# A change to a kernel

A Trainium2 kernel in raw Bass for eight cores. Each change is traced through the code before it is run; then its result is given, and at the end why.

## The inputs

From the reference program:

~~~python
kernel_name = 'mk_decoder_postln_d2_seqx_r8_44b737'
~~~

The reference program's inputs, by name, type and shape, before any split over the cores:

~~~text
x: float32 [32, 64, 256]
ctx_1024: float32 [32, 64, 128]
mask_BxS2_bf1: bool [32, 64]
L0_attn_Wq: float32 [256, 256]
L0_attn_Wk: float32 [16, 256]
L0_attn_Wv: float32 [16, 256]
L0_attn_Wo: float32 [256, 256]
L0_xattn_Wq: float32 [256, 2048]
L0_xattn_Wk: float32 [128, 2048]
L0_xattn_Wv: float32 [128, 2048]
L0_xattn_Wo: float32 [2048, 256]
L0_xattn_gq: float32 [128]
L0_xattn_gk: float32 [128]
L0_ffn_w_gate: int8 [256, 1024]
L0_ffn_w_up: int8 [256, 1024]
L0_ffn_w_down: int8 [1024, 256]
L0_ffn_s_gate: float32 [1024]
L0_ffn_s_up: float32 [1024]
L0_ffn_s_down: float32 [256]
L1_attn_Wq_c: float32 [256, 64]
L1_attn_Wq_up: float32 [64, 2048]
L1_attn_Wk: float32 [256, 128]
L1_attn_Wv: float32 [256, 128]
L1_attn_W_comp: float32 [4096, 128]
L1_attn_q_norm_w: float32 [128]
L1_attn_k_norm_w: float32 [128]
L1_attn_sink: float32 [16]
L1_attn_Wg: float32 [4, 512, 256]
L1_attn_Wo: float32 [1024, 256]
L1_xattn_Wq: float32 [256, 2048]
L1_xattn_Wk: float32 [128, 1024]
L1_xattn_Wv: float32 [128, 1024]
L1_xattn_Wo: float32 [2048, 256]
L1_ffn_wq_gate: int32 [704, 256]
L1_ffn_s_gate: float32 [704]
L1_ffn_wq_up: int32 [704, 256]
L1_ffn_s_up: float32 [704]
L1_ffn_wq_down: int32 [256, 704]
L1_ffn_s_down: float32 [256]
~~~

## The kernel

This version passes the check below. Parts that the changes do not touch are left out, as marked.

~~~python
from contextlib import ExitStack
import concourse.bass as bass
from concourse import mybir
F32 = mybir.dt.float32
BF16 = mybir.dt.bfloat16
F32R = mybir.dt.float32r
I32 = mybir.dt.int32
I8 = mybir.dt.int8
U8 = mybir.dt.uint8
ALU = mybir.AluOpType
ACT = mybir.ActivationFunctionType
AX = mybir.AxisListType
NCORES = 8
P = 128
B, T, D = 32, 64, 256
CB = B // NCORES
CN = CB * T
NT = CN // P
KD = D // P
H, HD = 16, 128
NP = H // 2
NU = H // 4
KV = 8
NB = 4
W1 = T + NB
NEG = -1e30
LN_EPS = 1e-5
FF0 = 1024 // P
FF1_SIZES = [128] * 5 + [64]
FF1N = 704
FF1P = 6 * P
KEY_BANK = {("kt0", 2): 4, ("kt0", 3): 5, ("kt0", 6): 4, ("kt0", 7): 5}
def step_order():
    both = (0, 1)
    turned0, valued0 = (lambda p: [("vt0", p)] if p < NP else []), (lambda p: [("v0", p, j) for j in both])
    early = [("k0", i) for i in range(8)] + turned0(0) + turned0(1)
    for p in range(NP - 1):
        early += valued0(p) + turned0(p + 2)
    early += [("kt0", 0), ("kt0", 1)] + valued0(NP - 1)
    turned1, valued1 = (lambda g: [("vt1", g)]), (lambda g: [("v1", p, j) for p in (2 * g, 2 * g + 1) for j in both])
# ... lines 41 to 52 stand in the diff
        at[name] = (n, b, uses[b])
    return steps, at
STEPS, STEP_AT = step_order()
LAST_V1 = {b: max((n for n in STEPS if n[0] == "v1" and STEP_AT[n][1] == b), key=STEPS.index) for b in (0, 1, 7)}
class Order:
    def __init__(self, eng, sem):
        self.eng, self.sem, self.n = eng, sem, 0
    def count(self, ins):
        ins.then_inc(self.sem, 1)
        self.n += 1
        return self.n
    def then(self, ins):
        self.eng.wait_ge(self.sem, self.count(ins))
def build(nc, a, out):
    ctx = ExitStack()
    step_no = {name: n for name, (n, _, _) in STEP_AT.items()}
    with ctx:
# ... lines 70 to 77 left out
        def view(region, at, *shape):
# ... lines 79 to 81 left out
            v = region[:, at:at + n]
# ... lines 83 to 94 left out
        X = sb("X", [P, NT, D])
# ... lines 96 to 98 left out
        Y = sb("Y", [P, NT, D])
# ... lines 100 to 128 left out
        ps = ctx.enter_context(nc.psum_tensor("ps", [P, 8, 512], F32))
# ... lines 130 to 133 left out
        sd0, sd1, sinkB = view(late, 300, D), view(late, 556, D), view(late, 812, H)
# ... lines 135 to 139 left out
        xk_w, xv_w, xo_w = view(S1, 0, H * HD), view(S1, 2048, H, HD), view(S1, 4096, H, D)
        x1v_w, x1o_w, x1k_w, up_w = view(S1, 0, KV, HD), view(S1, 1024, H, D), view(S1, 5120, KV, HD), view(S1, 6144, NU, 4, P)
        f1_f32, f1_tail = view(S1, 0, 4096), view(S1, 4096, D)
        xq_w = x1q_w = view(S2, 0, KD, H * HD)
        x1q_lo = view(S2r, 0, KD, H * HD)
        VO = S3[:].rearrange("p (q b n) -> p q b n", b=CB, n=D)
        kT0, comp_w, kT1 = view(S4, 0, H, CN), view(S4, 0, 16 * KD, HD), view(S4, 0, KV, CN)
        kraw, qT = view(S5, 0, NT, H, HD), view(S5, 0, H, CN)
        a0q_w, rot0, a0o_w = view(S6, 0, 2 * KD, D), view(S6, 1024, 2, D), view(S6, 1536, KD, D)
        k0T, q0T, v0bd = view(S6, 2048, CN), view(S6, 2304, 2, CN), view(S6, 2816, CB, 32)
        kbd, e0 = view(S6, 2944, CB, 8 * T), view(S6, 4992, 2, 8 * T)
        wg_w, wo_w = view(S6, 0, H, D), view(S6, 4096, 8, D)
        f1d = [view(S6r, 0, 6, D), view(S6r, 6 * D, 6, D)]
        W0 = S7r
        f0g_w, f0u_w, f0d_w = view(W0, 0, KD, 1024), view(W0, 2048, KD, 1024), view(W0, 4096, FF0, D)
        f1g = [view(S7r, 2 * KD * FF1P * s, KD, FF1P) for s in range(2)]
        f1u = [view(S7r, 2 * KD * FF1P * s + KD * FF1P, KD, FF1P) for s in range(2)]
        qcT, keysT, vals = view(S7, 0, CN), view(S7, 256, CB, W1), view(S7, 528, CB, HD)
        l1t1, l1t2, l1k = (view(S7, 1040 + CN * j, CN) for j in range(3))
        rotA, rotB = view(S7, 1808, 2, 2 * CN), view(S7, 2832, 2, 2 * CN)
        keysS = view(S7, 5136, CB, W1)
        x1q_hi = view(S7r, 1040, KD, H * HD)
        ckv, ckt, kwB = view(S7, 3856, HD)[0:16], view(S7, 3984, HD)[0:16], view(S7, 4112, HD)[0:16]
        cq_w, k1_w, v1_w = view(small, 0, KD, 64), view(small, 128, KD, HD), view(small, 384, KD, HD)
        raw0 = view(HL, 0, 1536).bitcast(I32)
        SQ = view(OT, 0, 2, 4, CN)
        SQ1 = OT[:].rearrange("p (s i a m) -> p s i a m", s=2, i=2, a=2)
        silu_b = view(OT, 0, 2, CN)
        OTu = OT[:].rearrange("p (s t h m) -> p s t h m", s=2, t=NT, h=4)
        rrows = [view(VT[:].rearrange("p a b -> p (a b)"), 0, CN)] * 2 + [view(PT, 0, CN)]
        PT0, OT0 = view(PT, 0, 512), view(PT, 512, 2, P)
        PTx = PT[:].rearrange("p (s q t m) -> p s q t m", s=2, q=2, t=NT)
        PTl = PT[:].rearrange("p (q t l m) -> p q t l m", q=2, t=NT, l=2)
        E64 = Eflat[:, 0:2 * 8 * T].rearrange("p (r g k) -> p r g k", r=2, k=T)
        E = Eflat[:].rearrange("p (r g k) -> p r g k", r=2, k=W1)
# ... lines 175 to 184 stand in the diff
                                    "x1q", "f1", "ck", "out"))
        d_xk, d_xo = [sem(f"d_xk{i}") for i in range(2)], [sem(f"d_xo{i}") for i in range(2)]
        v_own, a_own, g_own = sem("v_own"), sem("a_own"), sem("g_own")
        const_v, const_g, const_a = sem("const_v"), sem("const_g"), sem("const_a")
        step_mm, step_free = sem("step_mm"), {b: sem(f"step_free{b}") for b in (0, 1, 3, 4, 5, 7)}
        xt_psum, xt_ready = sem("xt_psum"), sem("xt_ready")
        y_done, y_read, ln_var, ln_log, ln_std, ln_done = (sem(n) for n in ("y_done", "y_read", "ln_var", "ln_log", "ln_std", "ln_done"))
        a0_w, a0_qmm, a0_kmm, a0_vmm, a0_q, a0_k, a0_vbd, a0_kbd = (
            sem("a0_" + n) for n in ("w", "qmm", "kmm", "vmm", "q", "k", "vbd", "kbd"))
        k_sq, k_red, k_ln, k_rs, k_norm = (sem("k_" + n) for n in ("sq", "red", "ln", "rs", "norm"))
        q_sq, q_sum, r_ln, r_row, r_T, r_rq = (sem(n) for n in ("q_sq", "q_sum", "r_ln", "r_row", "r_T", "r_rq"))
        rope_done, plain_done, rot_read = sem("rope_done"), sem("plain_done"), sem("rot_read")
        f0_cvt, f1_cvt, f1_hi, f1_int = (sem(n) for n in ("f0_cvt", "f1_cvt", "f1_hi", "f1_int"))
        q1_whi, q1_wlo, q1_xhi, q1_xlo = (sem("q1_" + n) for n in ("whi", "wlo", "xhi", "xlo"))
        g_mm, g_cp = sem("g_mm"), sem("g_cp")
        f_xhi, f_xlo, f_mm, f_silu, f_hid, f_hhi, f_hlo, f_down = (
            [sem(f"f{i}_{n}") for i in range(2)] for n in ("xhi", "xlo", "mm", "silu", "hid", "hhi", "hlo", "down"))
        (l_qcmm, l_qc, l_kmm, l_kcp, l_ckmm, l_cksum, l_ksq, l_ksum, l_kln, l_krs, l_keys, l_ckss, l_ckln, l_ckrs, l_ckv, l_ckT) = (
# ... lines 203 to 206 left out
        def unit(n, *more):
            U = Unit()
# ... lines 209 to 214 left out
        U4, _ = unit("xa1")
# ... lines 216 to 219 left out
        def bank(i, n=512):
            return ps[:, i, 0:n]
        def step_bank(*step):
            return STEP_AT[step][1]
        def wait_copied(eng, *step):
            _, b, use = STEP_AT[step]
            eng.wait_ge(step_free[b], use)
        Yp = ps[:, 6, :].rearrange("p (t n) -> p t n", n=D)
        block = ctx.enter_context(nc.Block())
        @block.sync
        def _(sp):
            def load(dst, src, s):
                sp.dma_start(dst, src).then_inc(s, 16)
# ... lines 233 to 259 left out
            for b in range(CB):
                sp.dma_start(vals[T:W1, b, :], ckv[NB * b:NB * b + NB, :]).then_inc(d_ck, 16)
            sp.wait_ge(step_mm, step_no["v1", NP - 1, 1] + 1)
            raw1 = f1_f32.bitcast(I32)
            load(raw1, a["f1"], d_f1)
            load(f1_tail[0:64].bitcast(I32), a["f1_tail"], d_f1)
# ... lines 266 to 271 left out
        def _(g):
# ... lines 273 to 278 left out
            for i, rows in ((0, slice(0, 64)), (1, slice(64, P))):
# ... lines 280 to 293 left out
            g.wait_ge(d_f0, 16)
            for c in range(N_F0):
                cut = slice(768 * c, 768 * c + 768)
                g.tensor_copy(W0[:, cut], raw0.bitcast(I8)[:, cut]).then_inc(f0_cvt, 1)
            g.wait_ge(k_rs, 1)
            for i in range(8):
                t, q = i % 2, i // 2
                raw = kraw[:, t, 4 * q:4 * q + 4, :]
                g.tensor_tensor(raw, raw, krs0[:, t, 4 * q:4 * q + 4].unsqueeze(2).broadcast_to([P, 4, HD]),
                                ALU.mult).then_inc(k_norm, 1)
            for c in range(NU):
                cut = slice(512 * c, 512 * c + 512)
                g.wait_ge(q1_whi, c + 1)
                g.tensor_tensor(x1q_lo[:, :, cut], x1q_w[:, :, cut], x1q_hi[:, :, cut].bitcast(F32), ALU.subtract).then_inc(q1_wlo, 1)
# ... lines 308 to 317 stand in the diff
                    g.tensor_tensor(lo, src, hi, ALU.subtract).then_inc(f1_cvt, 1)
            for w in f1g + f1u:
                g.tensor_scalar(w[:, :, FF1N:FF1P], ones[:].rearrange("p (k n) -> p k n", k=KD), 0.0, None, ALU.mult).then_inc(f1_cvt, 1)
        @block.tensor
        def _(pe):
            mm = pe.matmul
            issued = []
            def step(*name):
                n = len(issued)
                assert STEPS[n] == name, (STEPS[n], name)
                issued.append(name)
                _, b, use = STEP_AT[name]
                if use >= 2:
                    pe.wait_ge(step_free[b], use - 1)
# ... lines 332 to 338 left out
            def cross_keys0(i):
# ... lines 340 to 345 left out
                mm(bank(b), ctxT[:, t * P:(t + 1) * P], xk_w[:, q * 512:(q + 1) * 512], start=True, stop=True).then_inc(step_mm, 1)
# ... lines 347 to 358 left out
            def values_out(vo, p, half, o_w, slot, shared):
                b = step(vo, p, half)
                wait_copied(pe, "vt" + vo[1], slot)
                for j in range(2):
                    for l in range(2):
                        s = 2 * half + j
                        x = VT[:, slot % 2, (p % 2 if shared else l) * CN + s * T:(p % 2 if shared else l) * CN + (s + 1) * T]
                        last = mm(ps[64 * l:64 * l + 64, b, j * D:(j + 1) * D], x, o_w[:, 2 * p + l, :], start=True, stop=True,
                                  skip_group_check=True)
                last.then_inc(step_mm, 1)
# ... lines 369 to 373 left out
            def values0(p):
                if p % 4 == 0:
                    pe.wait_ge(d_xo[p // 4], 16)
                for half in range(2):
                    values_out("v0", p, half, xo_w, p, False)
                turned0(p + 2)
            def turned1(gr):
                if gr == 0:
                    pe.wait_ge(d_x1, 16)
                values_turned("vt1", gr, x1v_w)
            def values1_pair(p):
                for half in range(2):
                    values_out("v1", p, half, x1o_w, p // 2, True)
            def keys1(i):
                b = step("k1", i)
                for l in range(2):
                    last = mm(ps[:, b, l * CN:(l + 1) * CN], x1k_w[:, 2 * i + l, :], ctxT, start=True, stop=True, skip_group_check=True)
                last.then_inc(step_mm, 1)
# ... lines 392 to 406 left out
            def turned_sums(u):
                wait_copied(pe, "qr", u)
                wait_copied(pe, "qn", u)
                if u == 0:
                    pe.wait_ge(const_g, 7)
                    pe.wait_ge(y_read, 4)
                for i in range(2):
                    for a in range(2):
                        last = mm(ps[32 * a:32 * a + 32, scale_bank(2), 0:CN], picks[:, i, 3 - u:35 - u], SQ1[:, u % 2, i, a, :],
                                  start=u == 0 and i == 0, stop=u == NU - 1 and i == 1, skip_group_check=True)
                last.then_inc(q_sum, 1)
# ... lines 418 to 423 left out
            def score(U, u, b, w, keys, masked=False):
                if masked:
                    mm(bank(b), identb[:], vmaskb[:].rearrange("p q t l k -> p (q t l k)"), start=True, stop=False, skip_group_check=True)
# ... lines 427 to 446 left out
            def weigh_pairs(U, L, u):
                pe.wait_ge(U.pt_ready, u + 1)
                if u == 0:
                    pe.wait_ge(y_read, L + 1)
                for q in range(2):
                    for t in range(NT):
                        for j in range(2):
                            last = mm(ps[64 * j:64 * j + 64, 6, t * D:(t + 1) * D], PTx[:, u % 2, q, t, j * T:(j + 1) * T],
                                      VO[:, 2 * u + q, 2 * t + j, :], start=u == 0 and q == 0 and t == 0, stop=u == NU - 1 and q == 1,
                                      skip_group_check=True)
                last.then_inc(y_done if u == NU - 1 else U.o_done, 1)
# ... lines 458 to 467 left out
            def score0(u):
# ... lines 469 to 476 left out
                mm(bank(4 + u % 2), identb[:], causalb[:].rearrange("p h k -> p (h k)"), start=True, stop=False, skip_group_check=True)
# ... lines 478 to 556 left out
            weigh_pairs(U1, 1, 0)
            turned1(0)
            turned1(1)
            for u in range(2, NU):
                turn_pairs(U1, u)
                weigh_pairs(U1, 1, u - 1)
            weigh_pairs(U1, 1, NU - 1)
            values1_pair(0)
            values_out("v1", 1, 0, x1o_w, 0, True)
            transposes(2)
            values_out("v1", 1, 1, x1o_w, 0, True)
            def ffn(i, weights):
                L = (2, 5)[i]
# ... lines 570 to 574 left out
                for j in range(nj + 2):
                    if j < nj:
                        if j >= 2:
                            pe.wait_ge(f_hid[i], j - 1)
                        for n, (w, x) in enumerate(gu):
# ... lines 580 to 586 left out
                    if j >= 2:
# ... lines 588 to 591 left out
                        for n, (h, w) in enumerate(downs):
# ... lines 593 to 601 left out
            turned1(2)
            values1_pair(2)
            values_out("v1", 3, 0, x1o_w, 1, True)
            transposes(3)
            values_out("v1", 3, 1, x1o_w, 1, True)
# ... lines 607 to 636 left out
            def values3():
                at = step("va", 0)
                for b in range(CB):
                    for k in range(KD):
                        last = mm(ps[0:64, at, b * P:(b + 1) * P], XT[:, k, b * T:(b + 1) * T], v1_w[:, k, :], start=k == 0, stop=k == 1,
                                  skip_group_check=True)
                last.then_inc(step_mm, 1)
# ... lines 644 to 654 left out
                if u == 1:
                    pe.wait_ge(l_kcp, 1)
                for a in range(2):
                    last = mm(ps[:, qn, a * CN:(a + 1) * CN], up_w[0:64, u, 2 + a, :], qcT[0:64, :], start=True, stop=True, skip_group_check=True)
                last.then_inc(step_mm, 1)
            compressed()
            pe.wait_ge(l_qc, 1)
            pe.wait_ge(d_up, 16)
            rope_pair(0)
            plain(0)
            pe.wait_ge(l_ksq, 1)
            mm(ps[:, 2, 0:CN], ones[:], l1k, start=True, stop=True).then_inc(l_ksum, 1)
            rope_pair(1)
            plain(1)
            turned_sums(0)
            rope_pair(2)
            plain(2)
            pe.wait_ge(l_ckv, 1)
            pe.transpose(ps[:, 2, CN:CN + 16], ckv, ident[0:16, 0:16]).then_inc(l_ckT, 1)
            turned_sums(1)
# ... lines 675 to 683 stand in the diff
                pe.wait_ge(U3.ot_a, u + 1)
                if u == 0:
                    pe.wait_ge(d_l1o, 16)
                    pe.wait_ge(r_rq, 3)
                    wait_copied(pe, *LAST_V1[7])
                else:
                    pe.wait_ge(g_cp, u)
                for half in range(KD):
                    for h in range(4):
                        last = mm(ps[:, 7, half * CN:(half + 1) * CN], wg_w[:, 4 * u + h, half * P:(half + 1) * P], OTu[:, u % 2, :, h, :],
                                  start=h == 0, stop=h == 3, skip_group_check=True)
                last.then_inc(g_mm, 1)
            def project(u):
                pe.wait_ge(g_cp, u + 1)
                if u == 0:
                    pe.wait_ge(y_read, 4)
                for half in range(KD):
                    for t in range(NT):
# ... lines 702 to 712 stand in the diff
                    for t in range(NT):
                        for l in range(2):
# ... lines 715 to 721 stand in the diff
                pe.wait_ge(U3.pt_ready, u + 1)
# ... lines 723 to 730 stand in the diff
                        last = mm(o, vals[0:W1, 2 * t + j, :], PTl[0:W1, :, t, :, j * T:(j + 1) * T], start=True, stop=True,
                                  skip_group_check=True)
                last.then_inc(U3.v_done, 1)
                if u + 2 < NU:
                    score3(u + 2)
# ... lines 736 to 743 stand in the diff
                for i in (2 * u, 2 * u + 1):
                    wait_copied(pe, "q1", i)
                if u >= 2:
                    pe.wait_ge(U4.s_free, u - 1)
                score(U4, u, 4 + u % 2, T, lambda h, s: kT1[:, h // 2, s * T:(s + 1) * T], masked=True)
            for i in range(NP):
                b = step("q1", i)
                if i == 0:
                    pe.wait_ge(q1_xhi, 1)
                pe.wait_ge(q1_whi, i // 2 + 1)
                pe.wait_ge(q1_wlo, i // 2 + 1)
                for l in range(2):
                    h = 2 * i + l
                    for n, (w, x) in enumerate(((x1q_hi, x_hi), (x1q_lo, x_hi), (x1q_hi, x_lo))):
                        if x is x_lo and h == 0:
                            pe.wait_ge(q1_xlo, 1)
                        for k in range(KD):
                            last = mm(ps[:, b, l * CN:(l + 1) * CN], w[:, k, h * HD:(h + 1) * HD], x[:, k, :], start=n == 0 and k == 0,
                                      stop=n == 2 and k == 1, skip_group_check=True)
                last.then_inc(step_mm, 1)
                if i == 2:
                    score4(0)
                if i == 4:
                    score4(1)
                if i == 6:
                    turn_pairs(U4, 0)
# ... lines 770 to 778 stand in the diff
            transposes(5)
            pe.wait_ge(f1_hi, 4)
            pe.wait_ge(f1_cvt, 12)
            ffn(1, [(f1g[s], f1u[s], f1d[s]) for s in range(2)])
            assert len(issued) == len(STEPS)
        @block.scalar
        def _(act):
            act_ = act.activation
            def step_copy(dst, step):
                n, b, _ = STEP_AT[step]
                act.wait_ge(step_mm, n + 1)
                act_(dst, bank(b), ACT.Copy).then_inc(step_free[b], 1)
            def xt_copy(n):
                act.wait_ge(xt_psum, n)
                act_(XT.rearrange("p k n -> p (k n)"), bank(7), ACT.Copy).then_inc(xt_ready, 1)
# ... lines 794 to 798 left out
            def values_copy(vo, p, half):
                step_copy(VO[:, p, 2 * half:2 * half + 2, :].rearrange("p b n -> p (b n)"), (vo, p, half))
# ... lines 801 to 816 left out
            act_(q0T.rearrange("p a n -> p (a n)"), bank(5), ACT.Copy).then_inc(a0_q, 1)
# ... lines 818 to 823 left out
            for u in range(4):
# ... lines 825 to 827 left out
                act_(PT0, bank(3), ACT.Copy).then_inc(U0.pt_ready, 1)
                for p in (2 * u, 2 * u + 1):
                    if p < NP - 1:
                        values_copy("v0", p, 1)
# ... lines 832 to 840 left out
            def turned_keys(i):
                n, b, _ = STEP_AT["kt0", i]
                act.wait_ge(step_mm, n + 1)
                act_(kT0[:, 2 * i:2 * i + 2, :].rearrange("p h n -> p (h n)"), bank(b), ACT.Copy, scale=gqk_c).then_inc(step_free[b], 1)
# ... lines 845 to 848 left out
            values_copy("v0", NP - 1, 1)
# ... lines 850 to 861 left out
            def turned_pairs(U, u):
# ... lines 863 to 865 left out
                act_(PTx[:, u % 2].rearrange("p q t m -> p (q t m)"), bank(2 + u % 2), ACT.Copy).then_inc(U.pt_ready, 1)
            def turned1(gr):
                step_copy(VT[:, gr % 2, :], ("vt1", gr))
# ... lines 869 to 877 left out
            act_(SQ[:, 1, 2:4, :].rearrange("p h n -> p (h n)"), bank(last_b), ACT.Square).then_inc(q_sq, 1)
# ... lines 879 to 884 left out
            turned1(0)
            turned1(1)
# ... lines 887 to 889 left out
            values_copy("v1", 0, 0)
            ln_rstd(1)
            values_copy("v1", 0, 1)
            def ffn(i, sg, xt_no, L):
# ... lines 894 to 898 left out
                act_(x_hi.rearrange("p k n -> p (k n)"), bank(7), ACT.Copy).then_inc(f_xhi[i], 1)
                if i == 0:
                    values_copy("v1", 1, 1)
                for j in range(nj + 1):
# ... lines 903 to 908 left out
                    if j >= 1:
# ... lines 910 to 913 left out
                        act_(h_hi[0:m, (j - 1) % 2, :], silu_b[0:m, (j - 1) % 2, :], ACT.Copy).then_inc(f_hhi[i], 1)
                act.preload_act_table_set("natural_log_exp_and_others")
            ffn(0, sg0, 2, 2)
            turned1(2)
            values_copy("v1", 2, 0)
            ln_rstd(2)
            values_copy("v1", 2, 1)
            xt_copy(3)
            values_copy("v1", 3, 1)
            act.wait_ge(l_qcmm, 1)
            act_(qcT, ps[:, 2, 0:CN], ACT.Copy).then_inc(l_qc, 1)
            def plain_copy(u):
                n, b, _ = STEP_AT["qn", u]
                act.wait_ge(step_mm, n + 1)
                for q, rows in ((0, slice(64, P)), (1, slice(0, 64))):
                    h = 4 * u + 2 * q
                    act_(qT[rows, h:h + 2, :].rearrange("p h n -> p (h n)"), ps[rows, b, :], ACT.Copy).then_inc(plain_done, 1)
                if u >= 2:
                    act.wait_ge(q_sum, NU + u - 1)
                act_(SQ1[:, u % 2, 1].rearrange("p a m -> p (a m)"), bank(b), ACT.Square).then_inc(step_free[b], 1)
            def turned_squares(u):
                _, b, _ = STEP_AT["qr", u]
                act.wait_ge(rot_read, u + 1)
                act_(SQ1[:, u % 2, 0].rearrange("p a m -> p (a m)"), bank(b), ACT.Square).then_inc(step_free[b], 1)
# ... lines 938 to 943 stand in the diff
            act_(cks[:, 1:2], cks[:, 0:1], ACT.Ln, scale=1.0 / HD, bias=eps6[0:16]).then_inc(l_ckln, 1)
            act.wait_ge(l_ckln, 1)
            act_(cks[:, 2:3], cks[:, 1:2], ACT.Exp, scale=-0.5).then_inc(l_ckrs, 1)
            act.wait_ge(const_v, 3)
            act_(sinkexp8[:], sinkexp8[:], ACT.Exp).then_inc(const_a, 1)
            act.wait_ge(l_ksum, 1)
# ... lines 950 to 965 stand in the diff
                act.wait_ge(U3.tanh, u + 1)
                for q in range(2):
                    for l in range(2):
# ... lines 969 to 991 stand in the diff
                act_(OTu[:, u % 2, 1].rearrange("p h m -> p (h m)"), bank(1), ACT.Copy).then_inc(U3.ot_a, 1)
                if u + 2 < NU:
                    exp3(u + 2)
                if u == 0:
                    act.wait_ge(d_x1q, 16)
                    act.wait_ge(rope_done, NP)
                    act.wait_ge(d_ck, 16 * CB)
                cut = slice(512 * u, 512 * u + 512)
                act_(x1q_hi[:, :, cut], x1q_w[:, :, cut], ACT.Copy).then_inc(q1_whi, 1)
                if u == 2:
                    act.wait_ge(d_f1, 32)
                for c in ((), (), (0, 1), (2, 3))[u]:
                    part = f1_f32[:, 1024 * c:1024 * c + 1024]
# ... lines 1005 to 1033 stand in the diff
        @block.vector
        def _(v):
            order = Order(v, v_own)
            tt, ts_, red = v.tensor_tensor, v.tensor_scalar, v.tensor_reduce
            def layer_norm(L, scale_row=None, beside=None):
                v.wait_ge(y_done, L + 1)
                if scale_row is None:
                    tt(Y[:], Yp, X[:], ALU.add).then_inc(y_read, 1)
                else:
                    tt(Y[:], Yp, scale_row.unsqueeze(1).broadcast_to([P, NT, D]), ALU.mult).then_inc(y_read, 1)
                v.wait_ge(y_read, L + 2)
                if scale_row is not None:
                    order.then(tt(Y[:], Y[:], X[:], ALU.add))
                for t in range(NT):
                    stats = v.bn_stats(bst[:, t, :], Y[:, t, :])
                order.then(stats)
                for t in range(NT):
                    aggregate = v.bn_aggr(mv[:, t, :], bst[:, t, :])
                aggregate.then_inc(ln_var, 1)
                if beside:
                    beside()
                v.wait_ge(ln_std, L + 1)
                for t in range(NT):
                    ts_(X[:, t, :], Y[:, t, :], mv[:, t, 0:1], rstd[:, t:t + 1], ALU.subtract, ALU.mult).then_inc(ln_done, 1)
                v.wait_ge(ln_done, NT * (L + 1))
            def over(x, n):
                return x.unsqueeze(2).broadcast_to([P, 8, n])
            def step_wait(step):
                v.wait_ge(step_mm, step_no[step] + 1)
                return step_bank(*step)
            def values_copy(vo, p, half):
                b = step_wait((vo, p, half))
                v.tensor_copy(VO[:, p, 2 * half:2 * half + 2, :].rearrange("p b n -> p (b n)"), bank(b)).then_inc(step_free[b], 1)
# ... lines 1067 to 1074 left out
            v.tensor_copy(k0T, bank(2, CN)).then_inc(a0_k, 1)
# ... lines 1076 to 1083 left out
            def raw_keys(i):
                t, q = i % 2, i // 2
                b = step_wait(("k0", i))
                v.tensor_copy(kraw[:, t, 4 * q:4 * q + 4, :].rearrange("p h n -> p (h n)"), bank(b)).then_inc(step_free[b], 1)
# ... lines 1088 to 1091 left out
            def front0(u):
                e = e0[:, u % 2, :].rearrange("p (h k) -> p h k", k=T)
                s = bank(4 + u % 2).rearrange("p (h k) -> p h k", k=T)
# ... lines 1095 to 1124 left out
            for f in range(2):
                w = a0q_w[:, KD * f:KD * f + KD, :]
                order.then(tt(w, w, rot0[:, f, :].unsqueeze(1).broadcast_to([P, KD, D]), ALU.mult))
# ... lines 1128 to 1134 left out
            for u in range(4):
                values_copy("v0", 2 * u, 0)
# ... lines 1137 to 1149 left out
                v.tensor_copy(OT0[:, u % 2, :], bank(2, P)).then_inc(U0.ot_v, 1)
                if u < 3:
                    values_copy("v0", 2 * u + 1, 0)
            v.wait_ge(const_v, 2)
            def turned_keys(i):
                b = step_wait(("kt0", i))
                v.tensor_scalar(kT0[:, 2 * i:2 * i + 2, :].rearrange("p h n -> p (h n)"), bank(b), gqk_c, None,
                                ALU.mult).then_inc(step_free[b], 1)
            v.wait_ge(d_x, 16)
            layer_norm(0, beside=lambda: values_copy("v0", NP - 1, 0))
            for i in (3, 5, 6, 7):
                turned_keys(i)
            def softmax_max(U, u, beside=None):
                e, s = E64[:, u % 2], bank(4 + u % 2).rearrange("p (g k) -> p g k", k=T)
# ... lines 1164 to 1167 left out
                if beside:
                    beside()
# ... lines 1170 to 1184 left out
            def query_scales(n):
                units = (slice(0, NU // 2), slice(NU // 2, NU), slice(0, NU))[n]
# ... lines 1187 to 1197 left out
            for i in range(NP - 1):
                b = step_wait(("q0", i))
                v.tensor_copy(qT[:, 2 * i:2 * i + 2, :].rearrange("p h n -> p (h n)"), bank(b)).then_inc(step_free[b], 1)
# ... lines 1201 to 1214 left out
            softmax_max(U1, 3, beside=lambda: query_scales(1)).then_inc(U1.s_free, 1)
# ... lines 1216 to 1219 left out
            layer_norm(1)
            values_copy("v1", 1, 0)
            def ffn(i, su, xt_no):
# ... lines 1223 to 1225 left out
                tt(x_lo.rearrange("p k n -> p (k n)"), bank(7), x_hi.rearrange("p k n -> p (k n)").bitcast(F32),
# ... lines 1227 to 1239 left out
            layer_norm(2, sd0)
            values_copy("v1", 3, 0)
# ... lines 1242 to 1252 left out
            def rotate(u):
                b = step_wait(("qr", u))
                straight = tt(r3(rotA[:, u % 2, :]), r3(bank(b)), cosq, ALU.mult)
                straight.then_inc(rot_read, 1)
                b = step_wait(("qp", u))
                crossed = tt(r3(rotB[:, u % 2, :]), r3(bank(b)), turnq, ALU.mult)
                crossed.then_inc(step_free[b], 1)
                v.wait_ge(rot_read, u + 1)
                wait_copied(v, "qp", u)
                for q, rows in ((0, slice(0, 64)), (1, slice(64, P))):
                    h = 4 * u + 2 * q
                    tt(qT[rows, h:h + 2, :].rearrange("p h n -> p (h n)"), rotA[rows, u % 2, :], rotB[rows, u % 2, :],
                       ALU.add).then_inc(rope_done, 1)
            v.wait_ge(l_ckmm, 1)
            order.then(v.tensor_copy(ckt, ps[0:16, 5, 0:HD]))
            for g in range(1, 4):
                add = tt(ckt, ckt, ps[32 * g:32 * g + 16, 5, 0:HD], ALU.add)
                if g < 3:
# ... lines 1271 to 1280 stand in the diff
                                   op1=ALU.mult).then_inc(l_keys, 1)
            v.wait_ge(l_ckT, 1)
            ts_(keysT[:, :, T:W1], ps[:, 2, CN:CN + 16].rearrange("p (b n) -> p b n", n=NB), qw_c, None, ALU.mult).then_inc(l_keys, 1)
            v.wait_ge(l_keys, 2)
            for lower, upper in ((slice(0, 64), slice(64, P)), (slice(64, P), slice(0, 64))):
# ... lines 1286 to 1291 stand in the diff
                v.wait_ge(U3.v_done, u + 1)
                if u >= 2:
                    v.wait_ge(U3.o_done, u - 1)
                v.tensor_copy(OTu[:, u % 2, 0].rearrange("p h m -> p (h m)"), bank(0)).then_inc(U3.ot_v, 1)
            def front3(u):
                e = E[:, u % 2]
                v.wait_ge(U3.s_done, u + 1)
                if u >= 2:
                    v.wait_ge(U3.t_done, u - 1)
                tt(e.rearrange("p (q g) k -> p q g k", q=2), ps[:, score_bank3(u):score_bank3(u) + 2, 0:4 * W1].rearrange("p q (g k) -> p q g k", k=W1),
                   rq[:, u, :].rearrange("p (q g) -> p q g", q=2).unsqueeze(3).broadcast_to([P, 2, 4, W1]), ALU.mult).then_inc(U3.s_free, 1)
            def compressed3(u):
                e = E[:, u % 2]
                v.wait_ge(U3.s_free, u + 1)
# ... lines 1306 to 1316 left out
                csummed = order.count(red(csum[:], c, AX.X, ALU.add))
                v.wait_ge(v_own, summed)
                added = order.count(tt(sm[:], sm[:], sinkexp8[:, u, :], ALU.add))
                v.wait_ge(v_own, csummed)
                cinverse = order.count(v.reciprocal(cinv[:], csum[:]))
                v.wait_ge(v_own, added)
                inverse = order.count(v.reciprocal(rs[:], sm[:]))
                v.wait_ge(v_own, cinverse)
                tt(e[:, :, T:W1], c[:, :, 0:NB], over(cinv[:], NB), ALU.mult)
                v.wait_ge(v_own, inverse)
                tt(sw, sw, over(rs[:], T), ALU.mult).then_inc(U3.p_ready, 1)
            def group_copy(u):
                v.wait_ge(g_mm, u + 1)
                if u >= 2:
# ... lines 1331 to 1344 stand in the diff
                if u + 1 < NU:
                    back3(u + 1)
                out_copy3(u)
                if u + 2 < NU:
# ... lines 1349 to 1355 stand in the diff
                softmax_max(U4, u).then_inc(U4.s_free, 1)
            for u in range(2):
                softmax_divide(U4, u, masked=True)
            for u in range(2, NU):
                softmax_max(U4, u).then_inc(U4.s_free, 1)
                softmax_divide(U4, u, masked=True)
            layer_norm(4)
            ffn(1, su1, 5)
            layer_norm(5, sd1)
def tables():
    import numpy as np
    f = np.float32
    pos = np.arange(T, dtype=f)
    tok = np.arange(P) % T
# ... lines 1370 to 1373 left out
    part = np.arange(D) % 16
# ... lines 1375 to 1378 left out
    return {
# ... lines 1380 to 1383 left out
        "cos0": np.cos(fr0)[np.arange(D) // 16, part % 4].astype(f),
        "sin0": (np.sin(fr0)[np.arange(D) // 16, part % 4] * sign0).astype(f),
# ... lines 1386 to 1389 left out
def layouts(i):
# ... lines 1391 to 1419 left out
    shared = {
# ... lines 1421 to 1433 left out
        "l1_o": side(folded(g["L1_attn_Wg"].reshape(H * HD, D)), folded(g["L1_attn_Wo"])),
        "x1_q": folded(g["L1_xattn_Wq"]), "x1": side(g["L1_xattn_Wv"], folded(g["L1_xattn_Wo"]), g["L1_xattn_Wk"]),
        "f1": side(folded(g["L1_ffn_wq_gate"].T), folded(g["L1_ffn_wq_up"].T), folded(g["L1_ffn_wq_down"].T[:640])),
        "f1_tail": g["L1_ffn_wq_down"].T[640:],
    }
    a0_kv = side(folded(np.tile(kT[:, straight], (1, 8))), folded(g["L0_attn_Wv"].T))
    x = g["x"].reshape(NCORES, NT, P, D).transpose(0, 2, 1, 3).reshape(NCORES, P, NT * D)
    xT = g["x"].reshape(NCORES, CN, D).transpose(0, 2, 1)
# ... lines 1442 to 1446 left out
def kernel(**inputs):
# ... lines 1448 to 1453 left out
    out = nc.dram_tensor("out", (NT, P, D), F32, kind="ExternalOutput").ap()
    build(nc, aps, out)
    r = run_bass_kernel_spmd(nc, arrays, core_ids=list(range(NCORES)))
    return np.concatenate([r.results[c]["out"].reshape(CB, T, D) for c in range(NCORES)], 0)
~~~

## The check

Each version is built for the chip and then run in the instruction-level simulator with its race detector on. The run must end, and the outputs must be finite and agree with the reference within bounds. A version can fail by a data race, a semaphore race, a deadlock, NaN or inf, wrong values, a read of memory that it has not written, or a refusal by the build. The simulator fills memory that was never written with NaN and refuses most reads of bytes that still belong to an earlier tile.

## Change 1, to the kernel above

~~~diff
--- before.py
+++ after.py
@@ -41,12 +41,12 @@
     late = [("kt0", i) for i in range(2, 8)] + [("q0", i) for i in range(NP)]
     late += turned1(0) + turned1(1) + valued1(0) + turned1(2) + valued1(1)
     rope = [(name, u) for u in range(NU) for name in ("qr", "qp", "qn")]
-    behind = valued1(2)[0:2] + [("va", 0)] + valued1(2)[2:4] + turned1(3) + valued1(3)
+    behind = [("v1", 4, 0), ("va", 0), ("v1", 4, 1), ("v1", 5, 0), ("vt1", 3), ("v1", 5, 1)] + valued1(3)
     rest = [("k1", i) for i in range(4)] + [("q1", i) for i in range(NP)]
     steps, uses, at = early + late + rope + behind + rest, {}, {}
     fixed = dict(KEY_BANK)
     fixed.update(zip(rope, (0, 1, 7, 4, 5, 3, 0, 1, 7, 4, 5, 0)))
-    fixed.update({name: (1, 7, 0)[n % 3] for n, name in enumerate(behind)})
+    fixed.update(zip(behind, (1, 0, 7, 1, 0, 7, 1, 0, 1, 7)))
     for n, name in enumerate(steps):
         b = fixed[name] if name in fixed else (0, 1, 7)[n % 3] if n < len(early) else n % 2
         uses[b] = uses.get(b, 0) + 1
@@ -175,10 +175,10 @@
         ksq = view(S4, 0, 8, 512)
         x_hi, x_lo = (r[:, 0:KD * CN].rearrange("p (k n) -> p k n", k=KD) for r in (HI, LO))
         f1_raw = [f1_f32[:, 1408 * j:1408 * (j + 1)].rearrange("p (k n) -> p k n", n=FF1N) for j in range(2)]
-        f1_parts = ((f1g, f1_raw[0], slice(0, P), (slice(None), slice(0, FF1N))),
-                    (f1u, f1_raw[1], slice(0, P), (slice(None), slice(0, FF1N))),
-                    (f1d, f1_f32[:, 2816:4096].rearrange("p (j n) -> p j n", n=D), slice(0, P), (slice(0, 5), slice(None))),
-                    (f1d, f1_tail[0:64], slice(0, 64), (5, slice(None))))
+        f1_parts = ((f1d, f1_f32[:, 2816:4096].rearrange("p (j n) -> p j n", n=D), slice(0, P), (slice(0, 5), slice(None))),
+                    (f1d, f1_tail[0:64], slice(0, 64), (5, slice(None))),
+                    (f1g, f1_raw[0], slice(0, P), (slice(None), slice(0, FF1N))),
+                    (f1u, f1_raw[1], slice(0, P), (slice(None), slice(0, FF1N))))
         h_hi, h_lo = (r[:, KD * CN:2 * KD * CN].rearrange("p (k n) -> p k n", k=2) for r in (HI, LO))
         (d_x, d_first, d_early, d_a0, d_a0o, d_xv, d_xq, d_const, d_f0, d_l1, d_l1o, d_up, d_comp, d_x1, d_kw, d_x1q, d_f1, d_ck, d_out) = (
             sem("d_" + n) for n in ("x", "first", "early", "a0", "a0o", "xv", "xq", "const", "f0", "l1", "l1o", "up", "comp", "x1", "kw",
@@ -308,10 +308,10 @@
             for n, (w, src, p, at) in enumerate(f1_parts):
                 g.wait_ge(f1_hi, n + 1)
                 lo, hi = w[1][(p,) + at], w[0][(p,) + at].bitcast(F32)
-                if n < 2:
+                if n >= 2:
                     for k in range(KD):
                         g.tensor_tensor(lo[:, k], src[:, k], hi[:, k], ALU.subtract).then_inc(f1_cvt, 1)
-                elif n == 2:
+                elif n == 0:
                     for k in range(0, 5, 2):
                         g.tensor_tensor(lo[:, k:min(k + 2, 5)], src[:, k:min(k + 2, 5)], hi[:, k:min(k + 2, 5)], ALU.subtract).then_inc(f1_cvt, 1)
                 else:
@@ -675,9 +675,10 @@
             rope_pair(3)
             plain(3)
             turned_sums(2)
-            values1_pair(4)
+            values_out("v1", 4, 0, x1o_w, 2, True)
+            turned_sums(NU - 1)
             score3(0)
-            turned_sums(NU - 1)
+            values3()
             score3(1)
             def group_product(u):
                 pe.wait_ge(U3.ot_v, u + 1)
@@ -702,11 +703,11 @@
                         last = mm(Yp[:, t, :], VT[:, u % 2, half * CN + t * P:half * CN + (t + 1) * P], wo_w[:, KD * u + half, :],
                                   start=u == 0 and half == 0 and t == 0, stop=u == NU - 1 and half == KD - 1, skip_group_check=True)
                 last.then_inc(y_done if u == NU - 1 else U3.o_done, 1)
-            values3()
             query_scales(2)
-            values1_pair(5)
+            values_out("v1", 4, 1, x1o_w, 2, True)
+            values_out("v1", 5, 0, x1o_w, 2, True)
             turned1(3)
-            values_out("v1", 6, 0, x1o_w, 3, True)
+            values_out("v1", 5, 1, x1o_w, 2, True)
             for u in range(NU):
                 pe.wait_ge(U3.p_ready, u + 1)
                 for q in range(2):
@@ -715,7 +716,7 @@
                             last = pe.transpose(ps[0:W1, 4 + q, (t * 2 + l) * P:(t * 2 + l + 1) * P], E[:, u % 2, (q * NT + t) * 2 + l, :], ident)
                 last.then_inc(U3.t_done, 1)
                 if u == 0:
-                    values_out("v1", 6, 1, x1o_w, 3, True)
+                    values1_pair(6)
                     values1_pair(7)
                 if u >= 1:
                     group_product(u - 1)
@@ -723,8 +724,8 @@
                 if u == 0:
                     pe.wait_ge(d_ck, 16 * CB)
                     wait_copied(pe, "va", 0)
-                    for b in range(2):
-                        wait_copied(pe, *LAST_V1[b])
+                    wait_copied(pe, *LAST_V1[0])
+                    wait_copied(pe, *LAST_V1[1])
                 for t in range(NT):
                     for j in range(2):
                         o = bank(t).rearrange("p (q l m) -> p q l m", q=2, l=2)[:, :, :, j * T:(j + 1) * T]
@@ -736,8 +737,9 @@
                 if u >= 1:
                     project(u - 1)
             group_product(NU - 1)
+            keys1(0)
             project(NU - 1)
-            for i in range(4):
+            for i in range(1, 4):
                 keys1(i)
             transposes(4)
             def score4(u):
@@ -770,9 +772,9 @@
                     score4(2)
             for u in range(1, NU):
                 turn_pairs(U4, u)
-                weigh_pairs(U4, 4, u - 1)
                 if u == 1:
                     score4(3)
+                weigh_pairs(U4, 4, u - 1)
             weigh_pairs(U4, 4, NU - 1)
             for _ in range(3):
                 mm(bank(0), ident, VO[:, 0, 0:2, :].rearrange("p b n -> p (b n)"), start=True, stop=True)
@@ -938,6 +940,7 @@
             act.wait_ge(l_kcp, 1)
             act_(l1k, ps[:, 3, 0:CN], ACT.Square).then_inc(l_ksq, 1)
             plain_copy(0)
+            turned_squares(0)
             act.wait_ge(l_cksum, 1)
             act_(ckv, ckt, ACT.Square, accum_out=cks[:, 0:1]).then_inc(l_ckss, 1)
             act.wait_ge(l_ckss, 1)
@@ -950,16 +953,13 @@
             act_(l1k, ps[:, 2, 0:CN], ACT.Ln, scale=1.0 / HD, bias=eps6).then_inc(l_kln, 1)
             act.wait_ge(l_kln, 1)
             act_(l1k, l1k, ACT.Exp, scale=-0.5).then_inc(l_krs, 1)
-            for u in range(NU):
-                if u >= 1:
-                    plain_copy(u)
-                if u == NU - 1:
-                    values_copy("v1", 4, 0)
+            for u in range(1, NU):
+                plain_copy(u)
                 turned_squares(u)
+            values_copy("v1", 4, 0)
             q_scales(2, 1.0, eps6b)
             act.preload_act_table_set("exp_and_others")
-            values_copy("v1", 4, 1)
-            def exp3(u, beside=None):
+            def exp3(u):
                 act.wait_ge(U3.s_free, u + 1)
                 sw = E[:, u % 2, :, 0:T]
                 act_(sw, sw, ACT.Tanh, scale=1.0 / 50.0).then_inc(U3.tanh, 1)
@@ -969,23 +969,21 @@
                         h = 4 * u + 2 * q + l
                         x = E[:, u % 2, 4 * q:4 * q + 4, 0:T].rearrange("p (t l) k -> p l t k", l=2)[:, l]
                         act_(x, x, ACT.Exp, scale=50.0, bias=sinkneg[:, h:h + 1]).then_inc(U3.exp, 1)
-                if beside:
-                    beside()
                 act.wait_ge(U3.cz, u + 1)
                 act_(cb[:, u % 2], cb[:, u % 2], ACT.Exp).then_inc(U3.cexp, 1)
-            def first_values():
-                values_copy("v1", 5, 0)
-                values_copy("v1", 5, 1)
-                turned1(3)
             exp3(0)
-            exp3(1, first_values)
-            values_copy("v1", 6, 0)
-            values_copy("v1", 7, 0)
+            values_copy("v1", 5, 0)
+            turned1(3)
+            exp3(1)
             for u in range(NU):
                 act.wait_ge(U3.t_done, u + 1)
                 if u >= 1:
                     act.wait_ge(U3.v_done, u)
                 act_(PT[0:W1, :].rearrange("p (q m) -> p q m", q=2), ps[0:W1, 4:6, :], ACT.Copy).then_inc(U3.pt_ready, 1)
+                if u == 0:
+                    values_copy("v1", 6, 0)
+                    values_copy("v1", 7, 0)
+                    values_copy("v1", 7, 1)
                 act.wait_ge(U3.v_done, u + 1)
                 if u >= 2:
                     act.wait_ge(U3.o_done, u - 1)
@@ -1005,29 +1003,31 @@
                     act_(part, part.bitcast(I32), ACT.Identity, bias=minus128).then_inc(f1_int, 1)
             act_(f1_tail[0:64], f1_tail[0:64].bitcast(I32), ACT.Identity, bias=minus128[0:64]).then_inc(f1_int, 1)
             act.preload_act_table_set("natural_log_exp_and_others")
-            for k in range(4):
+            for k in (0, 2, 3):
                 step_copy(kT1[:, 2 * k:2 * k + 2, :].rearrange("p h n -> p (h n)"), ("k1", k))
-                if k == 2:
+                if k == 0:
                     ln_rstd(3)
             act.wait_ge(xt_psum, 4)
             act_(x_hi.rearrange("p k n -> p (k n)"), bank(7), ACT.Copy).then_inc(q1_xhi, 1)
+            def ffn1_high(n):
+                if n == 0:
+                    act.wait_ge(f1_int, 5)
+                w, src, p, at = f1_parts[n]
+                act_(w[0][(p,) + at], src, ACT.Copy).then_inc(f1_hi, 1)
             for i in range(NP):
                 step_copy(qT[:, 2 * i:2 * i + 2, :].rearrange("p h n -> p (h n)"), ("q1", i))
+                if i in (1, 2):
+                    ffn1_high(i - 1)
                 if i in (3, 5):
                     exp_pairs(U4, i // 2 - 1)
                 if i == 6:
                     turned_pairs(U4, 0)
-            def ffn1_high(u):
-                if u == 0:
-                    act.wait_ge(f1_int, 5)
-                for w, src, p, at in f1_parts[u:u + 1]:
-                    act_(w[0][(p,) + at], src, ACT.Copy).then_inc(f1_hi, 1)
             for u in range(NU):
                 if u >= 1:
                     turned_pairs(U4, u)
                 if u + 2 < NU:
                     exp_pairs(U4, u + 2)
-                ffn1_high(u)
+                    ffn1_high(u + 2)
             ln_rstd(4)
             ffn(1, sg1, 5, 5)
             ln_rstd(5)
@@ -1271,10 +1271,10 @@
                     order.then(add)
             add.then_inc(l_cksum, 1)
             rotate(0)
+            rotate(1)
             v.wait_ge(l_ckrs, 1)
             v.wait_ge(d_kw, 16)
             v.scalar_tensor_tensor(out=ckv, in0=ckt, scalar=cks[:, 2:3], in1=kwB, op0=ALU.mult, op1=ALU.mult).then_inc(l_ckv, 1)
-            rotate(1)
             v.wait_ge(l_krs, 1)
             v.wait_ge(l_kcp, 1)
             v.scalar_tensor_tensor(out=keysT[:, :, 0:T], in0=r3(l1t1), scalar=qkw_c, in1=r3(l1k), op0=ALU.mult,
@@ -1286,6 +1286,8 @@
                 v.tensor_copy(keysS[lower], keysT[upper]).then_inc(l_keys, 1)
             rotate(2)
             rotate(3)
+            b = step_wait(("va", 0))
+            v.tensor_copy(vals[0:T, :, :].rearrange("p b n -> p (b n)"), ps[0:T, b, :]).then_inc(step_free[b], 1)
             query_scales(2)
             v.wait_ge(const_a, 1)
             def out_copy3(u):
@@ -1331,14 +1333,13 @@
                     v.wait_ge(U3.o_done, u - 1)
                 v.tensor_copy(VT[:, u % 2, :], bank(7)).then_inc(g_cp, 1)
             front3(0)
+            values_copy("v1", 4, 1)
             compressed3(0)
             front3(1)
-            b = step_wait(("va", 0))
-            v.tensor_copy(vals[0:T, :, :].rearrange("p b n -> p (b n)"), ps[0:T, b, :]).then_inc(step_free[b], 1)
             back3(0)
             compressed3(1)
+            values_copy("v1", 5, 1)
             values_copy("v1", 6, 1)
-            values_copy("v1", 7, 1)
             for u in range(NU):
                 if u >= 1:
                     group_copy(u - 1)
@@ -1349,7 +1350,10 @@
                     front3(u + 2)
                     compressed3(u + 2)
             group_copy(NU - 1)
-            layer_norm(3)
+            def second_keys():
+                b = step_wait(("k1", 1))
+                v.tensor_copy(kT1[:, 2:4, :].rearrange("p h n -> p (h n)"), bank(b)).then_inc(step_free[b], 1)
+            layer_norm(3, beside=second_keys)
             v.wait_ge(q1_xhi, 1)
             tt(x_lo.rearrange("p k n -> p (k n)"), bank(7), x_hi.rearrange("p k n -> p (k n)").bitcast(F32), ALU.subtract).then_inc(q1_xlo, 1)
             for u in range(2):
~~~

### Trace

1. Hunks in order.
 - `behind` and its banks: order becomes v1(4,0), va, v1(4,1), v1(5,0), vt1 3, v1(5,1), v1(6,0), v1(6,1), v1(7,0), v1(7,1), on banks 1,0,7,1,0,7,1,0,1,7.
 - `f1_parts`: down part and tail first, then gate, up; GpSimd branches follow.
 - PE: `turned_sums(3)` before `score3(0)`, `values3()` between the two scores, the v1 products spread out, `keys1(0)` before `project(3)`, `score4(3)` before `weigh_pairs(U4, 4, 0)`.
 - ACT: `turned_squares(0)` earlier, value copies moved, k1 1 dropped, `ffn1_high` (S6, S7, `f1_hi`) moved.
 - V: `rotate(1)` earlier, va copy earlier, copies of (4,1), (5,1), (6,1), and k1 1 in `second_keys`.

2. Does PE issue match STEPS, which `assert STEPS[n] == name` checks? PE issues v1(4,0); `values3()`; v1(4,1); v1(5,0); `turned1(3)`; v1(5,1); at u = 0 pairs 6 and 7; then `keys1(0)` and `range(1, 4)`. This is exactly `behind` followed by `rest`. Step counts: early 34, late 25, rope 12, behind 10, so k1 0 is step 81 on bank 1, k1 1 on 0, k1 2 on 1, k1 3 on 0, q1 0 on 1.

3. Is every step copied exactly once? ACT: (4,0), (5,0), vt1 3, (6,0), (7,0), (7,1). V: va, (4,1), (5,1), (6,1). k1: ACT 0, 2, 3; V 1. Complete. Both engines increment `step_free[0]`, for example va (V), vt1 3 (ACT), (6,1) (V), k1 1 (V), k1 3 (ACT). Could increments swap? `pe.wait_ge(step_free[b], use - 1)` withholds each write until the preceding copy has signalled, so each value has one producer.

4. Rope section, hand run. V finishes `l_cksum`, then `rotate(0)`. ACT's `turned_squares(0)` waits `rot_read` 1, and only afterwards `l_cksum`, already signalled. V's `rotate(1)` now precedes the wait on `l_ckrs`. It needs qr1 and qp1. PE issues `rope_pair(1)` after `l_ksum`, which needs `l_ksq`; ACT emits that before `plain_copy(0)`. PE's wait on `l_ckv` comes later, after `plain(2)`. Meanwhile ACT reaches `l_ckrs` without needing `l_ckv`. No cycle.
 Middle trip: `plain_copy(2)` waits `q_sum` 5, given by `turned_sums(0)`, whose qr0 and qn0 are copied. Last: `plain_copy(3)` waits 6, given by `turned_sums(1)` after `l_ckv`.

5. Does the earlier `turned_squares(0)` overwrite live bytes? It writes OT columns 0 to 511, the range of `silu_b`. V's readers of `silu_b` belong to ffn 0, ahead of layer norm 2, whose chain precedes `rot_read` 1. ACT's own reads are earlier too. Closed by `act.wait_ge(rot_read, u + 1)`.

6. The junction before U3. PE v1(4,0) on bank 1 waits for qp2's copy by `rotate(2)`. `turned_sums(3)` needs qr3 and qn3 from ACT, both ahead of ACT's copy of (4,0). va on bank 0 waits for qn3's copy. V copies va after `rotate(3)`. The body of `score3` is left out; but formerly both scores stood before PE's `query_scales(2)`, which V's `query_scales(2)` answers, so neither can need V work after that point. V's va wait therefore meets PE progress unless unseen lines say otherwise.

7. vals is S7 columns 528 to 1039. Its earlier tenant there is W0, read by ffn 0; va follows on PE, and the Trainium skill's TensorE page gives program-order completion of matmuls. `keysT` ends at 528 and `l1t1` starts at 1040. The DMA touches partitions 64 to 67. No overlap.

8. Next stretch. PE v1(4,1) on bank 7 after qn2's copy; v1(5,0) on 1 after (4,0); vt1 3 on 0 after va; v1(5,1) on 7 after (4,1). V: `front3(0)`, copy (4,1), `compressed3(0)`, `front3(1)`, `back3(0)`, `compressed3(1)`, copies (5,1), (6,1). ACT: `exp3(0)`, (5,0), vt1 3, `exp3(1)`. `exp3(0)` waits `cz` 1, after V's (4,1), which PE issues without `front3`. `back3(0)` gives `p_ready` 1; PE transposes, then (6,0), (6,1) after vt1 3, (7,0) after ACT's (6,0), (7,1) after V's (5,1). ACT reaches (6,0) past `t_done` 1, signalled before those products. `v_done` 1 is awaited after ACT has copied (7,1). No cycle.

9. Banks 0 and 1 turn into U3 outputs: `LAST_V1` yields (6,1) and (7,0), and va is waited too. Bank 7 waits (7,1) in `group_product`. These three waits also cover every new VO write for `weigh_pairs(U4, ...)`. VT half 1 is rewritten by ACT's vt1 3 copy only after its `step_mm`, hence after the earlier readers on PE.

10. `keys1(0)` writes bank 1, last holding U3 outputs. Is ACT still reading? `group_product(3)` waits `U3.ot_a` 4 first. `keys1(1)` writes bank 0 after `U3.ot_v` 4. k1 2 waits ACT's copy 0; k1 3 waits V's copy 1. V reaches `second_keys` after `y_done` 4 from `project(3)`, then needs k1 1, free of `ln_std`. ACT does copy 0 and `ln_rstd(3)` on `ln_var`. Both proceed.

11. `score4` reads V's part of `kT1` but waits only q1 visibly. `keys1(3)` had already waited `step_free[0]` for k1 1, so PE has seen V's write; k1 0, 2 and 3 are covered by k1 2, q1 0 and q1 1.

12. Weight splitting. f1d is S6 0 to 3071, over `wg_w`. `ffn1_high(0)` follows q1 1's copy, after `group_product(3)` on PE. Gate and up cover S7 0 to 6143, including `x1q_hi` at 1040 to 5135; parts 2 and 3 run after all q1 copies, whose `step_mm` waits prove the reads finished. Counts: `f1_int` 4 + 1 = 5; `f1_hi` 4; `f1_cvt` 3 + 1 + 2 + 2 + 4 = 12. Raw data loading still follows v1(7,1), last of its kind.

13. `score4(3)` on bank 5 waits `U4.s_free` 2, from `softmax_max(U4, 1)`, and q1 6 and 7. `turn_pairs(U4, 1)` needs only the earlier units. Weighing 0 uses bank 6. No conflict.

14. No fault was found. The riskiest new access is V's write of `kT1[:, 2:4]`, formerly ACT's; the bank wait in `keys1(3)` closes it. The unseen bodies of `score3` and `query_scales`, and the left-out loads, leave some doubt. Forecast: the version passes.

Verdict before the run: it passes the check (chance of passing: 86 in 100).

### Result

The version failed with a data race.

~~~text
PsumBankConflict: PSUM bank conflict (core 0): PE WRITE(ps) and the earlier Activation READ(ps) both use PSUM bank 2, partitions 0-31, and nothing orders them: the earlier instruction is Activation instruction #101 and engine PE is only synchronized with Activation instructions through #99.
Prior Instruction I-1887 : ACT Activation wait:S[l_ksum]>=1 out=[dt.float32@S7_set+1552:[[6144, 128], [1, 256]]] in=[dt.float32@ps_set+1024:[[4096, 128], [1, 256]], dt.float32@eps_set+1:[[4, 128], [1, 1]], 0.0078125, 0] func=ActivationFunctionType.Ln  update:S[l_kln]++1
Current Instruction I-951 :  PE Matmult wait:S[l_ckv]>=1 out=[dt.float32@ps_set+1280:[[4096, 128], [1, 16]]] in=[dt.float32@early_set:[[456, 16], [1, 16]], dt.float32@S7_set+3856:[[6144, 16], [1, 128]]] start_tensor_calc=True stop_tensor_calc=True is_transpose=True tile_size=(32, 128) tile_position=(0, 0)  update:S[l_ckT]++1
~~~

## Trying a fix

PE's transpose of `ckv` writes bank 2, columns 256 to 271, while Activation instruction #101, the `ACT.Ln` into `l1k`, may still read columns 0 to 255. PE is synchronized with Activation only through #99, since `l_ckv` follows V's wait on `l_ckrs`, an increment ACT makes before the Ln. Formerly `turned_squares(0)` stood after the Ln. PE's qr2 reuses bank 0 and waits for the qr0 copy made there, so `rope_pair(2)`, ahead of the transpose, also ordered it after the Ln. The added early `turned_squares(0)` takes that cover away; the qn0 copy, which qn2 waits for on bank 7, is earlier too. The transpose needs the Ln's own completion, `l_kln`. A wait there keeps the early squares. At the other printed bank reuses, no second loss of this kind is visible.

~~~diff
--- before.py
+++ after.py
@@ -671,4 +671,5 @@
             plain(2)
             pe.wait_ge(l_ckv, 1)
+            pe.wait_ge(l_kln, 1)
             pe.transpose(ps[:, 2, CN:CN + 16], ckv, ident[0:16, 0:16]).then_inc(l_ckT, 1)
             turned_sums(1)
~~~

The Ln increments `l_kln` once, on completion, so the transpose follows its read of bank 2. No cycle arises: the Ln needs `l_ksum`, which PE issues earlier, and `rot_read` 1 and `l_cksum`, neither of which needs the transpose. The remaining risk is a second conflict hidden by the first, likely around the moved value products or the left-out bodies of `score3` and `query_scales`; the printed waits cover the rest, so passing is expected. Chance of passing: 80 in 100.

The patched version passed the check.

The run confirms that waiting for `l_kln` before the transpose orders the two uses of bank 2, and that neither a deadlock nor a second fault was hidden behind the conflict; the patched version was not run on a chip. The patch cures the fault and keeps the early `turned_squares(0)`. The overlap of the transpose with the Ln that it rules out is the conflict itself. Putting `turned_squares(0)` back behind the Ln would also mend it, by undoing that line.

## Why change 1 failed

The rule that decides the case is on the Trainium skill's PSUM page: a TensorE write and a ScalarE read at once in one bank and quadrant collide even at disjoint columns, giving an error and mostly wrong reads. Before the change, the first wait that protected these lines was `wait_copied(pe, "qr", u)` in `turned_sums(0)`, even ahead of qr2's wait in `step`. Both counted a copy that ACT then made after the Ln. On a chip the same would be expected if the two accesses overlapped in time; this version was not run there.

The trace in hindsight. Step 4 is true as far as it goes but stops short. It examined the moved `turned_squares(0)` only for cycles ("No cycle.") and noted that `turned_sums(0)` finds "qr0 and qn0 are copied" without asking what that copy's position used to prove. Step 5 tested the move only against OT's earlier accesses. It was assumed that an earlier release is harmless if nobody deadlocks and its own data are safe.

The printed lines showed otherwise: the Ln reads `ps[:, 2, 0:CN]`, and PE writes `ps[:, 2, CN:CN + 16]` with no printed wait left that reaches the Ln. Steps 9 and 10 checked how banks 0, 1 and 7 change hands; no step visited bank 2. Step 14's forecast of a pass is false, and the riskiest access was not the `kT1` write it names.

To carry over. When a change moves an instruction whose semaphore count another engine awaits, list the instructions it used to follow and now precedes, and check that each of their accesses is still ordered, by some wait, before that other engine's next conflicting access. In SBUF that usually means the same bytes with at least one write. In PSUM it means the same bank and quadrant, even at disjoint columns.
